# A change to a kernel

A Trainium2 kernel in raw Bass. Each change is traced through the code before it is run; then its result is given, and at the end why.

## The inputs

From the reference program:

~~~python
kernel_name = 'mk_gnn_resnorm_d2_gnn_r32_d3fb3a'
~~~

The reference program's inputs, by name, type and shape:

~~~text
x: float32 [3125, 128]
src: int32 [103125]
dst: int32 [103125]
edge_attr_64: float32 [103125, 64]
edge_weight: float32 [103125]
L1_gnn_W_node: float32 [128, 128]
L1_gnn_W_edge: float32 [128, 64]
L1_gnn_a: float32 [4, 96]
~~~

## The kernel

This version passes the check below. Parts that the changes do not touch are left out, as marked.

~~~python
from contextlib import ExitStack
import numpy as np
import concourse.bass as bass
from concourse import mybir
F32, BF16, I32 = mybir.dt.float32, mybir.dt.bfloat16, mybir.dt.int32
ALU, ACT = mybir.AluOpType, mybir.ActivationFunctionType
AX = mybir.AxisListType
P = 128
N, D, E, DE = 3125, 128, 103125, 64
H, HD = 4, 32
NB = -(-N // P)
NL = N - (NB - 1) * P
NP = NB * P
NT = -(-E // P)
EL = E - (NT - 1) * P
TR = 7
RW = TR * P
RF, RL = divmod(E, RW)
RR = RF + 1
TP = RR * TR
BT = 2 * NB + 1
BTP = BT + 1
HT = BTP // 2
SLOTS = P * NB * BT
REC = 8
SG = 62
SH = SG // 2
NG = NT // SG
assert NG * SG == NT and RR <= P and BT == 51 and HT == 26
LAYERS = 3
EPS = 1e-5
BANK = 512
BPB = BANK // P
RING = 5
assert NB % RING == 0
def banks_of(n):
    return [list(range(s, min(s + BPB, n))) for s in range(0, n, BPB)]
def build(nc, x, src, dst, edge_attr, edge_weight, w_node, w_edge, att, out):
    ctx = ExitStack()
    slots = nc.dram_tensor("slots", (SLOTS + P, REC), F32, kind="Internal").ap()
    adj = nc.dram_tensor("adj", (NB, P, NP), F32, kind="Internal").ap()
    with ctx:
        def sb(name, shape, dt, c=ctx):
            return c.enter_context(nc.sbuf_tensor(name, shape, dt))
        def sem(name):
            return ctx.enter_context(nc.semaphore(name))
        ident = sb("ident", [P, P], F32)
        identb = sb("identb", [P, P], BF16)
        ones = sb("ones", [P, P], F32)
# ... lines 50 to 54 left out
        acc = sb("acc", [P, NB, D], F32)
        rec = sb("rec", [P, TP, REC], F32)
        slot_i = sb("slot_i", [P, TP], I32)
        st_rec = sb("st_rec", [P, 2, SH, REC], F32)
        st_slot = sb("st_slot", [P, 2, SH], I32)
        acat = sb("acat", [P, 3, H], F32)
        wn = sb("wn", [P, D], F32)
        we2 = sb("we2", [P, 2, DE], F32)
        wext = sb("wext", [P, D + 2 * H], F32)
        wedge = sb("wedge", [P, 2 * H], F32)
        with ExitStack() as c:
            src_i, dst_i, w_r = sb("src_i", [P, RW], I32, c), sb("dst_i", [P, RW], I32, c), sb("w_r", [P, RW], F32, c)
            ti = sb("ti", [P, 2, RW], I32, c)
            srcb, dstb = sb("srcb", [P, RW], F32, c), sb("dstb", [P, RW], F32, c)
            src1, dst1 = sb("src1", [P, RW], F32, c), sb("dst1", [P, RW], F32, c)
            same = sb("same", [P, RW], F32, c)
            tmp = sb("tmp", [P, 4, RW], F32, c)
            rank = sb("rank", [P, RW], F32, c)
            lasts = sb("lasts", [P, NB], F32, c)
# ... lines 74 to 94 left out
        with ExitStack() as c:
# ... lines 96 to 109 left out
            msp = sb("msp", [P, 3, H], BF16, c)
            emn = sb("emn", [P, H], F32, c)
            me = sb("me", [P, BTP, H], F32, c)
            ex = sb("ex", [P, BTP, H + 1], F32, c)
            msg = sb("msg", [P, 2, BPB, D], F32, c)
            hsp = sb("hsp", [P, NB, 3, D + 2 * H], BF16, c)
        st = sb("st", [P, 4, NB], F32)
        hx = ablk[:, 0:2, :].rearrange("p r n -> p (r n)")[:, 0:NB * (D + 2 * H)].rearrange("p (b n) -> p b n", b=NB)
        bank = [ctx.enter_context(nc.psum_tensor(f"bank{i}", [P, BANK], F32)) for i in range(8)]
        names = """consts clears ld_idx ld_w ld_x zeroed ea0 ea1 first_ready base_ready ahead_bc
            ahead_ready base_ps wt_ps wt_sb eaT_ps eaT_sb se_ps se_free rec_se place_ready place_ps place_sb
            place_free rec_ready staged armed half0 half1 landed need_ready edge_done
            r3a r3b r3_free0 r3_free1 oh_ready oh_used0 row_ps row_free row_sb diag_ps row_add adj_out
            a0 a1 a2 a3 a4 a_used0 a_used1 a_used2 a_used3 a_used4 stage_sb stage_free lay_ps lay_sb lay_T cur_sb
            x1_ready x1T_ps x1T_sb h_ps h_sb h_split
            r6_in r6_free s6_ready tr_ps tr_sb at_ps at_sb atT_ps z_sb zT_ps zs_sb v_ps m_sb emn_sb mg_ps arg_sb ex_sb
            hg_ps msg_sb msg_used num_free y_sb outs rs_var rs_std""".split()
        s = {n: sem(n) for n in names}
        e_rows = lambda t: t[0:RF * RW].rearrange("(r w) -> r w", w=RW)
# ... lines 129 to 131 left out
        def _(sp):
# ... lines 133 to 136 left out
            for h in range(H):
                sp.dma_start(acat[h * HD:(h + 1) * HD, :, h], att[h, :].rearrange("(k d) -> d k", k=3),
                             allow_slow_non_contiguous=True).then_inc(s["ld_w"], 16)
            sp.dma_start(wn[:, :], w_node).then_inc(s["ld_w"], 16)
            for k in range(2):
                sp.dma_start(we2[:, k, :], w_edge).then_inc(s["ld_w"], 16)
            def load_attr(g, buf, tiles=SH, last=0):
                view = edge_attr[bass.ds(g * (SG * P), SG * P), :] if not last else None
                if view is not None:
                    view = view.rearrange("(k u p) d -> k p u d", k=2, p=P)
                    for k in range(2):
                        sp.dma_start(ea[:, buf, :, k, :], view[k]).then_inc(s[f"ea{buf}"], 16)
                else:
                    e0 = g * SG * P
                    sp.dma_start(ea[:, buf, :, 0, :], edge_attr[e0:e0 + SH * P, :].rearrange("(u p) d -> p u d", p=P))\
                        .then_inc(s[f"ea{buf}"], 16)
                    e0 += SH * P
                    sp.dma_start(ea[:, buf, 0:SH - 1, 1, :],
                                 edge_attr[e0:e0 + (SH - 1) * P, :].rearrange("(u p) d -> p u d", p=P))\
                        .then_inc(s[f"ea{buf}"], 16)
                    e0 += (SH - 1) * P
                    sp.dma_start(ea[0:EL, buf, SH - 1, 1, :], edge_attr[e0:E, :]).then_inc(s[f"ea{buf}"], 16)
            load_attr(0, 0)
            load_attr(1, 1)
# ... lines 161 to 165 left out
            sp.dma_start(xs[0:NL, NB - 1, :], x[(NB - 1) * P:N, :]).then_inc(s["ld_x"], 16)
            sp.dma_start(slots[0:SLOTS, :].rearrange("(p j t) f -> p j (t f)", p=P, j=NB),
                         zrec[:, :].rearrange("p (o n) -> p o n", o=1).broadcast_to([P, NB, BT * REC]))\
                .then_inc(s["zeroed"], 16)
            sp.dma_start(slots[SLOTS:SLOTS + P, :], zrec[:, 0:REC]).then_inc(s["zeroed"], 16)
            with sp.Fori(1, NG // 2) as g2:
                for buf in range(2):
                    sp.wait_ge(s["eaT_ps"], (g2 * 2 + (buf - 1)) * -(-SH // BPB))
                    load_attr(g2 * 2 + buf, buf)
            sp.wait_ge(s["eaT_ps"], (NG - 2) * -(-SH // BPB))
            load_attr(NG - 1, 0, last=1)
            sp.wait_ge(s["landed"], 2 * NG + 2)
            sp.wait_ge(s["edge_done"], 2)
            all_slots = slots[0:SLOTS, :].rearrange("(p t) f -> p (t f)", p=P)
            with sp.Fori(0, NB) as j:
                for c in range(2):
                    sp.wait_ge(s[f"r3_free{c}"], j)
                    n = HT if c == 0 else HT - 1
                    sp.dma_start(r3[:, c, 0:n, :].rearrange("p t f -> p (t f)"),
                                 all_slots[:, bass.ds(j * (BT * REC) + c * HT * REC, n * REC)])\
                        .then_inc(s["r3a" if c == 0 else "r3b"], 16)
            sp.wait_ge(s["adj_out"], 16 * NB)
            with sp.Fori(0, LAYERS * NB // RING) as r:
                for u in range(RING):
                    sp.wait_ge(s[f"a_used{u}"], r)
                    sp.dma_start(ablk[:, u, :], adj[bass.ds((r % (NB // RING)) * RING + u, 1), :, :]
                                 .rearrange("o p n -> (o p) n")).then_inc(s[f"a{u}"], 16)
            sp.wait_ge(s["h_split"], 1)
            with sp.Fori(0, NB) as j:
                sp.wait_ge(s["r6_free"], j)
                sp.dma_start(r6[:, 0:BT, :].rearrange("p t f -> p (t f)"),
                             all_slots[:, bass.ds(j * (BT * REC), BT * REC)]).then_inc(s["r6_in"], 16)
            sp.wait_ge(s["y_sb"], 1)
            sp.dma_start(out[0:(NB - 1) * P, :].rearrange("(b p) d -> p b d", p=P), cur[:, 0:NB - 1, :])\
                .then_inc(s["outs"], 16)
            sp.dma_start(out[(NB - 1) * P:N, :], cur[0:NL, NB - 1, :]).then_inc(s["outs"], 16)
            sp.wait_ge(s["outs"], 32)
        @block.gpsimd
        def _(pool):
            pool.memset(src_i[:, :], -1).then_inc(s["clears"], 1)
            pool.memset(dst_i[:, :], NP - 1).then_inc(s["clears"], 1)
            pool.memset(acat[:, :, :], 0.0).then_inc(s["clears"], 1)
            pool.memset(zrec[:, :], 0.0).then_inc(s["clears"], 1)
            c = s["consts"]
            pool.memset(w_r[:, :], 0.0).then_inc(c, 1)
            pool.memset(ident[:, :], 0.0).then_inc(c, 1)
            pool.memset(identb[:, :], 0.0).then_inc(c, 1)
            pool.memset(ones[:, :], 1.0).then_inc(c, 1)
            pool.memset(upper[:, :], 1.0).then_inc(c, 1)
            pool.memset(xs[:, NB - 1, :], 0.0).then_inc(c, 1)
            pool.memset(trash[:, 1:2], 1.0).then_inc(c, 1)
            pool.memset(zerob[:, :], 0.0).then_inc(c, 1)
            pool.memset(rec[:, :, 3:4], 0.0).then_inc(c, 1)
            pool.wait_ge(c, 9)
            pool.affine_select(out=ident[:, :], in_=ident[:, :], compare_op=ALU.not_equal, fill=1.0, base=0,
                               pattern=[[-1, P]], channel_multiplier=1).then_inc(c, 1)
            pool.affine_select(out=identb[:, :], in_=identb[:, :], compare_op=ALU.not_equal, fill=1.0, base=0,
                               pattern=[[-1, P]], channel_multiplier=1).then_inc(c, 1)
            pool.affine_select(out=upper[:, :], in_=upper[:, :], compare_op=ALU.is_ge, fill=0.0, base=-1,
                               pattern=[[1, P]], channel_multiplier=-1).then_inc(c, 1)
            pool.affine_select(out=trash[:, 1:2], in_=trash[:, 1:2], compare_op=ALU.is_ge, fill=0.0, base=EL - 1,
                               pattern=[[0, 1]], channel_multiplier=-1).then_inc(c, 1)
            pool.iota(trash[:, 0:1], pattern=[[0, 1]], base=SLOTS, channel_multiplier=1,
                      allow_small_or_imprecise_dtypes=True).then_inc(c, 1)
            pool.iota(iota_n[:, :], pattern=[[1, P]], base=1, channel_multiplier=0,
                      allow_small_or_imprecise_dtypes=True).then_inc(c, 1)
            pool.iota(iota_nt[:, :, :], pattern=[[1, P], [0, BTP]], base=1, channel_multiplier=0,
                      allow_small_or_imprecise_dtypes=True).then_inc(c, 1)
            pool.wait_ge(s["zeroed"], 32)
            pool.wait_ge(s["rec_ready"], 1)
            pool.wait_ge(s["rec_se"], NG)
            with pool.Fori(0, NG) as g:
                for k in range(2):
                    half = s[f"half{k}"]
                    pool.wait_ge(half, g * (16 * SH))
                    pool.sem_inc(s["landed"], 1)
                    pool.tensor_copy(st_rec[:, k, :, :], rec[:, bass.ds(g * SG + k * SH, SH), :]).then_inc(s["staged"], 1)
                    pool.tensor_copy(st_slot[:, k, :], slot_i[:, bass.ds(g * SG + k * SH, SH)]).then_inc(s["staged"], 1)
                    pool.wait_ge(s["staged"], g * 4 + (2 * k + 2))
                    pool.sem_inc(s["armed"], 1)
                    for u in range(SH):
                        pool.indirect_dma_start(
                            out=slots, out_offset=bass.IndirectOffsetOnAxis(ap=st_slot[:, k, u:u + 1], axis=0),
                            in_=st_rec[:, k, u, :], in_offset=None).then_inc(half, 16)
            for k in range(2):
                pool.wait_ge(s[f"half{k}"], NG * 16 * SH)
                pool.sem_inc(s["landed"], 1)
        @block.tensor
        def _(pe):
            pe.wait_ge(s["consts"], 16)
            pe.wait_ge(s["ld_w"], 16 * (H + 3))
            pe.transpose(bank[0][:, 0:D], wn[:, :], ident[:, :])
            pe.matmul(bank[1][:, 0:2 * H], wn[:, :], acat[:, 0:2, :].rearrange("p k h -> p (k h)"),
                      start=True, stop=True)
            pe.matmul(bank[2][:, 0:H], we2[:, :, :].rearrange("p k d -> p (k d)"), acat[:, 2, :],
                      start=True, stop=True).then_inc(s["wt_ps"], 1)
            pe.wait_ge(s["first_ready"], 1)
            pe.matmul(bank[3][:, 0:P], ones[:, :], diag[:, :], start=True, stop=True).then_inc(s["ahead_bc"], 1)
            pe.wait_ge(s["ahead_ready"], 1)
            pe.matmul(bank[4][:, 0:NB], ahead[:, :], lasts[:, :], start=True, stop=True).then_inc(s["base_ps"], 1)
            pe.wait_ge(s["wt_sb"], 1)
            chunks = [list(range(u, min(u + BPB, SH))) for u in range(0, SH, BPB)]
            NC = len(chunks)
            def group(g, buf, load_count):
                pe.wait_ge(s[f"ea{buf}"], load_count)
                for ci in range(NC + 1):
                    if ci < NC:
                        r = ci % 2
                        pe.wait_ge(s["eaT_sb"], g * NC + (ci - 1) if ci else g * NC - 0)
                        for k, u in enumerate(chunks[ci]):
                            m = pe.transpose(bank[5 + r][:, k * P:(k + 1) * P],
                                             ea[:, buf, u, :, :].rearrange("p k d -> p (k d)"), ident[:, :])
                        m.then_inc(s["eaT_ps"], 1)
                    if ci >= 1:
                        if ci == 1:
                            pe.wait_ge(s["rec_se"], g)
                        pe.wait_ge(s["eaT_sb"], g * NC + ci)
                        for k, u in enumerate(chunks[ci - 1]):
                            m = pe.matmul(bank[7][:, u * 2 * H:(u + 1) * 2 * H],
                                          eaT[:, (ci - 1) % 2, k * P:(k + 1) * P], wedge[:, :], start=True, stop=True)
                m.then_inc(s["se_ps"], 1)
            with pe.Fori(0, NG // 2) as g2:
                for buf in range(2):
                    group(g2 * 2 + buf, buf, (g2 + 1) * 32)
            group(NG - 1, 0, NG // 2 * 32 + 48)
            pe.wait_ge(s["place_ready"], 1)
            for n in range(4 * TR):
                f, b = n // TR, n % TR
                if n >= 2:
                    pe.wait_ge(s["place_sb"], n - 1)
                a = (rank, w_r, src1, dst1)[f]
                pe.transpose(bank[n % 2][:, 0:P], a[:, b * P:(b + 1) * P], ident[:, :]).then_inc(s["place_ps"], 1)
            groups = banks_of(NB)
            with pe.Fori(0, NB) as j:
                for i in range(NB):
                    if i % BPB == 0:
                        pe.wait_ge(s["row_free"], j * len(groups) + i // BPB)
                    n = 0
                    for t in (2 * i, 2 * i + 1):
                        c, u = divmod(t, HT)
                        if u == 0:
                            pe.wait_ge(s["oh_ready"], j * 2 + (c + 1))
                        for k in range(3):
                            m = pe.matmul(bank[i // BPB][:, i % BPB * P:(i % BPB + 1) * P], oh_d[:, c, :, u],
                                          oh_w[:, c, k, :, u], start=(n == 0), stop=(n == 5))
                            n += 1
                    if i == groups[i // BPB][-1]:
                        m.then_inc(s["row_ps"], 1)
                    elif 2 * i + 1 == HT - 1:
                        m.then_inc(s["oh_used0"], 1)
                pe.wait_ge(s["row_add"], j)
                for k in range(3):
                    m = pe.matmul(bank[7][:, 0:P], oh_d[:, 1, :, BT - 1 - HT], oh_w[:, 1, k, :, BT - 1 - HT],
                                  start=(k == 0), stop=(k == 2))
                m.then_inc(s["diag_ps"], 1)
            with pe.Fori(0, LAYERS) as l:
                pe.wait_ge(s["row_sb"], NB * len(groups))
                pe.wait_ge(s["cur_sb"], l * len(groups) + 1)
                for g, bs in enumerate(groups):
                    pe.matmul(bank[g][:, 0:len(bs) * P], zerob[:, 0:P], zerob[:, 0:len(bs) * P], start=True, stop=False)
                with pe.Fori(0, NB // RING) as r:
                    for u in range(RING):
                        pe.wait_ge(s[f"a{u}"], (l * (NB // RING) + r + 1) * 16)
                        pe.wait_ge(s["stage_sb"], l * NB + r * RING + (u + 1))
                        for g, bs in enumerate(groups):
                            w = len(bs) * P
                            m = pe.matmul(bank[g][:, 0:w], stage[:, u, :], ablk[:, u, g * BANK:g * BANK + w],
                                          start=False, stop=False)
                        m.then_inc(s[f"a_used{u}"], 1)
                for g, bs in enumerate(groups):
                    m = pe.matmul(bank[g][:, 0:len(bs) * P], zerob[:, 0:P], zerob[:, 0:len(bs) * P], start=False, stop=True)
                    m.then_inc(s["lay_ps"], 1)
                for g, bs in enumerate(groups):
                    pe.wait_ge(s["lay_sb"], l * len(groups) + (g + 1))
                    for k, b in enumerate(bs):
                        m = pe.transpose(bank[g][:, k * P:(k + 1) * P], curT[:, b * P:(b + 1) * P], ident[:, :])
# ... lines 342 to 347 left out
            W = D + 2 * H
            for b in range(NB):
                g, k = divmod(b, 3)
                if k == 0:
                    pe.wait_ge(s["x1T_sb"], len(groups))
                    if g >= 8:
                        pe.wait_ge(s["h_sb"], g - 7)
                m = pe.matmul(bank[g % 8][:, k * W:(k + 1) * W], curT[:, b * P:(b + 1) * P], wext[:, :],
                              start=True, stop=True)
                if k == 2 or b == NB - 1:
                    m.then_inc(s["h_ps"], 1)
            pe.wait_ge(s["h_split"], 1)
            NQ = BTP // BPB
            with pe.Fori(0, NB) as j:
                pe.wait_ge(s["num_free"], j)
                pe.wait_ge(s["s6_ready"], j + 1)
                for n in range(2 * NQ):
                    q, k = divmod(n, 2)
                    if n >= 4:
                        pe.wait_ge(s["tr_sb"], j * (2 * NQ) + (n - 3))
                    for v in range(BPB):
                        t = BPB * q + v
                        if k == 0:
                            m = pe.transpose(bank[n % 4][:, v * P:(v + 1) * P], d6[:, t, :], ident[:, :])
                        else:
                            m = pe.transpose(bank[n % 4][:, 0:BANK // 2].bitcast(BF16)[:, v * P:(v + 1) * P],
                                             s6[:, :, t], identb[:, :])
                    m.then_inc(s["tr_ps"], 1)
                for t in range(BT):
                    if t % BPB == 0:
                        pe.wait_ge(s["tr_sb"], j * (2 * NQ) + (2 * (t // BPB) + 2))
                    o = bank[4 + t // 40][:, t % 40 * 3 * H:(t % 40 + 1) * 3 * H]
                    hs = hsp[:, t // 2, :, :] if t < BT - 1 else hsp[:, bass.ds(j, 1), :, :].rearrange("p o k n -> p (o k) n")
# ... lines 381 to 404 left out
                for q in range(NQ + 1):
# ... lines 406 to 416 left out
                    if q >= 1:
                        pe.wait_ge(s["msg_sb"], j * NQ + q)
                        for v in range(BPB):
                            t = BPB * (q - 1) + v
                            if t < BT:
                                pe.matmul(bank[5][:, 0:D], d6[:, t, :], msg[:, (q - 1) % 2, v, :],
                                          start=(t == 0), stop=(t == BT - 1))
                                m = pe.matmul(bank[6][:, 0:H + 1], d6[:, t, :], ex[:, t, :],
                                              start=(t == 0), stop=(t == BT - 1))
                        m.then_inc(s["msg_used"], 1)
        @block.scalar
        def _(act):
            act.wait_ge(s["wt_ps"], 1)
            act.copy(wext[:, 0:D], bank[0][:, 0:D])
            act.copy(wext[:, D:D + 2 * H], bank[1][:, 0:2 * H])
            act.mul(wedge[:, :], ones[:, 0:2 * H], 0.0)
            act.drain()
            act.copy(wedge[0:DE, 0:H], bank[2][0:DE, 0:H])
            act.copy(wedge[DE:2 * DE, H:2 * H], bank[2][DE:2 * DE, 0:H])
            act.drain()
            act.nop().then_inc(s["wt_sb"], 1)
            NC = -(-SH // BPB)
            def group(g):
                for ci in range(NC):
                    act.wait_ge(s["eaT_ps"], g * NC + (ci + 1))
                    w = (min(SH, BPB * (ci + 1)) - BPB * ci) * P
                    act.copy(eaT[:, ci % 2, 0:w], bank[5 + ci % 2][:, 0:w]).then_inc(s["eaT_sb"], 1)
                act.wait_ge(s["se_ps"], g + 1)
                act.copy(rec[:, bass.ds(g * SG, SG), H:2 * H].rearrange("p (k u) f -> p u k f", k=2),
                         bank[7][:, 0:SH * 2 * H].rearrange("p (u k f) -> p u k f", k=2, f=H)).then_inc(s["rec_se"], 1)
            with act.Fori(0, NG // 2) as g2:
                for b in range(2):
                    group(g2 * 2 + b)
            group(NG - 1)
            act.nop().then_inc(s["edge_done"], 1)
            groups = banks_of(NB)
            with act.Fori(0, NB) as j:
                act.wait_ge(s["adj_out"], j * 16)
                for g, bs in enumerate(groups):
                    act.wait_ge(s["row_ps"], j * len(groups) + (g + 1))
                    act.copy(arow[:, g * BANK:g * BANK + len(bs) * P], bank[g][:, 0:len(bs) * P])
                    act.drain()
                    act.nop().then_inc(s["row_free"], 1)
                    act.nop().then_inc(s["row_sb"], 1)
                act.wait_ge(s["row_add"], j + 1)
                act.dma_start(adj[bass.ds(j, 1), :, :].rearrange("o p n -> (o p) n"), arow[:, :])\
                    .then_inc(s["adj_out"], 16)
            with act.Fori(0, LAYERS) as l:
                act.wait_ge(s["cur_sb"], l * len(groups) + 1)
                with act.Fori(0, NB // RING) as r:
                    for u in range(RING):
                        act.wait_ge(s[f"a_used{u}"], l * (NB // RING) + r)
                        act.copy(stage[:, u, :], cur[:, bass.ds(r * RING + u, 1), :].rearrange("p o n -> p (o n)"))\
                            .then_inc(s["stage_sb"], 1)
                for g, bs in enumerate(groups):
                    act.wait_ge(s["lay_ps"], l * len(groups) + (g + 1))
                    act.copy(curT[:, g * BANK:g * BANK + len(bs) * P], bank[g][:, 0:len(bs) * P]).then_inc(s["lay_sb"], 1)
            act.wait_ge(s["rs_var"], 1)
            act.activation(st[:, 2, :], st[:, 1, :], ACT.Sqrt).then_inc(s["rs_std"], 1)
            for g, bs in enumerate(groups):
                act.wait_ge(s["x1T_ps"], g + 1)
                act.copy(curT[:, g * BANK:g * BANK + len(bs) * P], bank[g][:, 0:len(bs) * P]).then_inc(s["x1T_sb"], 1)
            W = D + 2 * H
            for g in range(-(-NB // 3)):
                n = min(NB, 3 * g + 3) - 3 * g
                act.wait_ge(s["h_ps"], g + 1)
                act.copy(hx[:, 3 * g:3 * g + n, :].rearrange("p b n -> p (b n)"), bank[g % 8][:, 0:n * W]).then_inc(s["h_sb"], 1)
            act.wait_ge(s["h_split"], 1)
            NQ = BTP // BPB
            with act.Fori(0, NB) as j:
                act.wait_ge(s["num_free"], j)
                for n in range(2 * NQ):
                    q, k = divmod(n, 2)
                    act.wait_ge(s["tr_ps"], j * (2 * NQ) + (n + 1))
                    if k == 0:
                        act.copy(dT[:, BPB * q:BPB * (q + 1), :].rearrange("p t n -> p (t n)"), bank[n % 4][:, :])\
                            .then_inc(s["tr_sb"], 1)
                    else:
                        act.copy(sT[:, BPB * q:BPB * (q + 1), :].rearrange("p t n -> p (t n)"),
                                 bank[n % 4][:, 0:BANK // 2].bitcast(BF16)).then_inc(s["tr_sb"], 1)
                act.wait_ge(s["m_sb"], j + 1)
# ... lines 498 to 500 left out
            act.wait_ge(s["rs_var"], 2)
            act.activation(st[:, 2, :], st[:, 1, :], ACT.Sqrt).then_inc(s["rs_std"], 1)
        @block.vector
        def _(dve):
            def norm(dest, a, part):
                mean, var, std = st[:, 0, :], st[:, 1, :], st[:, 2, :]
                wide = lambda v: v.rearrange("p (b o) -> p b o", o=1).broadcast_to([P, NB, D])
# ... lines 508 to 516 left out
                dve.drain()
                dve.tensor_scalar(var, var, 1.0 / D, EPS, ALU.mult, ALU.add)
                dve.drain()
                dve.nop().then_inc(s["rs_var"], 1)
                dve.wait_ge(s["rs_std"], part)
                dve.reciprocal(st[:, 3, :], std)
                dve.drain()
                dve.tensor_tensor(dest, a, wide(st[:, 3, :]), ALU.mult)
                dve.drain()
            dve.wait_ge(s["ld_idx"], 64)
            dve.wait_ge(s["consts"], 16)
            dve.tensor_single_scalar(ti[:, 0, :], dst_i[:, :], 7, op=ALU.arith_shift_right)
            dve.tensor_single_scalar(ti[:, 1, :], src_i[:, :], 7, op=ALU.arith_shift_right)
            dve.drain()
            dve.tensor_copy(dstb[:, :], ti[:, 0, :])
            dve.tensor_copy(srcb[:, :], ti[:, 1, :])
            dve.drain()
            dve.tensor_scalar(diag[:, :], ident[:, :], dstb[:, 0:1], None, ALU.mult)
            dve.drain()
            dve.nop().then_inc(s["first_ready"], 1)
            dve.tensor_single_scalar(ti[:, 0, :], dst_i[:, :], P - 1, op=ALU.bitwise_and)
            dve.tensor_single_scalar(ti[:, 1, :], src_i[:, :], P - 1, op=ALU.bitwise_and)
# ... lines 539 to 554 left out
            dve.drain()
            dve.nop().then_inc(s["ahead_ready"], 1)
            dve.wait_ge(s["base_ps"], 1)
            dve.tensor_copy(base[:, :], bank[4][:, 0:NB])
# ... lines 559 to 592 left out
            dve.drain()
            dve.nop().then_inc(s["place_ready"], 1)
            for n in range(4 * TR):
                f, b = n // TR, n % TR
# ... lines 597 to 599 left out
            dve.drain()
            dve.tensor_copy(fix[:, 0:1], slot_i[:, NT - 1:NT])
            dve.drain()
            dve.tensor_tensor(fix[:, 1:2], fix[:, 0:1], trash[:, 0:1], ALU.subtract)
            dve.drain()
            dve.tensor_tensor(fix[:, 0:1], fix[:, 1:2], trash[:, 1:2], ALU.mult)
            dve.drain()
            dve.tensor_tensor(slot_i[:, NT - 1:NT], fix[:, 0:1], trash[:, 0:1], ALU.add)
            dve.drain()
            dve.nop().then_inc(s["rec_ready"], 1)
            dve.nop().then_inc(s["edge_done"], 1)
            dve.wait_ge(s["edge_done"], 2)
            dve.memset(r3[:, 1, HT - 1:HT, :], 0.0)
            iota_h = iota_nt[:, :, 0:HT]
            tall = lambda a: a.rearrange("p (o t) -> p o t", o=1).broadcast_to([P, P, HT])
            def one_hots(j, c):
                dve.wait_ge(s["r3a" if c == 0 else "r3b"], j * 16 + 16)
                r = r3[:, c, :, :]
                dve.tensor_copy(loc[:, c, 0, :], r[:, :, 1])
# ... lines 619 to 622 left out
                dve.drain()
                dve.nop().then_inc(s[f"r3_free{c}"], 1)
                dve.tensor_copy(wsp[:, c, 1, :], wres[:, c, 0, :])
                dve.drain()
                dve.tensor_tensor(wres[:, c, 1, :], wres[:, c, 0, :], wsp[:, c, 1, :], ALU.subtract)
                dve.drain()
                dve.tensor_copy(wsp[:, c, 2, :], wres[:, c, 1, :])
                dve.wait_ge(s["oh_used0" if c == 0 else "diag_ps"], j)
                dve.tensor_tensor(oh_s[:, c, :, :], iota_h, tall(loc[:, c, 0, :]), ALU.is_equal)
                dve.tensor_tensor(oh_d[:, c, :, :], iota_h, tall(loc[:, c, 1, :]), ALU.is_equal)
# ... lines 633 to 635 left out
                dve.drain()
                dve.nop().then_inc(s["oh_ready"], 1)
            def add_diagonal(j):
                dve.wait_ge(s["row_sb"], (j + 1) * len(banks_of(NB)))
                dve.wait_ge(s["diag_ps"], j + 1)
                a = arow[:, bass.ds(j * P, P)]
                dve.tensor_tensor(a, a, bank[7][:, 0:P], ALU.add)
                dve.drain()
                dve.nop().then_inc(s["row_add"], 1)
            one_hots(0, 0)
            one_hots(0, 1)
# ... lines 647 to 652 left out
            NGR = len(groups)
            dve.tensor_copy(cur[:, :, :], xs[:, :, :])
            dve.tensor_scalar(acc[:, :, :], xs[:, :, :], 2.0, None, ALU.mult)
            dve.drain()
            dve.nop().then_inc(s["cur_sb"], 1)
            for l in range(LAYERS):
                for g, bs in enumerate(groups):
# ... lines 660 to 664 left out
                    dve.drain()
                    dve.nop().then_inc(s["cur_sb"], 1)
            norm(cur[:, :, :], acc[:, :, :], 1)
            dve.nop().then_inc(s["x1_ready"], 1)
            dve.wait_ge(s["h_sb"], -(-NB // 3))
            for k in range(3):
# ... lines 671 to 680 left out
            dve.drain()
            dve.nop().then_inc(s["h_split"], 1)
            NQ = BTP // BPB
            RH = HT * H
            with dve.Fori(0, NB) as j:
# ... lines 686 to 693 left out
                dve.drain()
                dve.nop().then_inc(s["s6_ready"], 1)
                dve.wait_ge(s["at_ps"], j + 1)
                for lo, hi, b in ((0, 40, 4), (40, BT, 5)):
# ... lines 698 to 701 left out
                dve.drain()
                dve.nop().then_inc(s["r6_free"], 1)
                dve.scalar_tensor_tensor(out=sc[:, 0:BT, :], in0=sc2[:, 0:BT, :], scalar=0.2, in1=sc2[:, 0:BT, :],
                                         op0=ALU.mult, op1=ALU.max)
                dve.drain()
                dve.nop().then_inc(s["at_sb"], 1)
                dve.wait_ge(s["atT_ps"], j + 1)
                dve.tensor_copy(dlT[0:RH, :, :].rearrange("p k n -> p (k n)"), bank[6][0:RH, 2 * P:4 * P])
# ... lines 710 to 718 left out
                dve.drain()
                dve.nop().then_inc(s["z_sb"], 1)
                dve.wait_ge(s["zT_ps"], j + 1)
                dve.tensor_copy(zs[:, :, :].rearrange("p t h -> p (t h)"), bank[7][:, 0:BTP * H])
                dve.drain()
                dve.nop().then_inc(s["zs_sb"], 1)
                dve.wait_ge(s["v_ps"], j + 1)
                dve.tensor_reduce(mm[:, 0, :], bank[0][:, 0:BT * H].rearrange("p (t h) -> p h t", h=H), AX.X, ALU.max)
# ... lines 727 to 736 left out
                dve.drain()
                dve.nop().then_inc(s["m_sb"], 1)
                dve.wait_ge(s["mg_ps"], j + 1)
                for lo, hi, b in ((0, 40, 1), (40, BT, 2)):
# ... lines 741 to 744 left out
                dve.drain()
                dve.nop().then_inc(s["arg_sb"], 1)
                dve.wait_ge(s["ex_sb"], j + 1)
                for q in range(NQ):
# ... lines 749 to 752 left out
                    dve.tensor_tensor(
                        msg[:, q % 2, 0:n, :].rearrange("p t (h d) -> p t h d", h=H),
                        bank[3 + q % 2][:, 0:n * P].rearrange("p (t h d) -> p t h d", h=H, d=HD),
                        ex[:, BPB * q:BPB * q + n, 0:H].rearrange("p t (h o) -> p t h o", o=1).broadcast_to([P, n, H, HD]),
                        ALU.mult).then_inc(s["msg_sb"], 1)
                dve.wait_ge(s["msg_used"], (j + 1) * NQ)
                dve.wait_ge(s["emn_sb"], j + 1)
# ... lines 760 to 770 left out
                dve.drain()
                dve.nop().then_inc(s["num_free"], 1)
            dve.tensor_tensor(acc[:, :, :], acc[:, :, :], cur[:, :, :], ALU.add)
            dve.drain()
            norm(cur[:, :, :], acc[:, :, :], 2)
            dve.nop().then_inc(s["y_sb"], 1)
INPUTS = ["x", "src", "dst", "edge_attr_64", "edge_weight", "L1_gnn_W_node", "L1_gnn_W_edge", "L1_gnn_a"]
def kernel(**inputs):
# ... lines 779 to 782 left out
    for name in INPUTS:
        a = np.ascontiguousarray(inputs[name])
        arrays[f"in_{name}"] = a
        args.append(nc.dram_tensor(f"in_{name}", a.shape, mybir.dt.from_np(a.dtype), kind="ExternalInput").ap())
    out = nc.dram_tensor("out", (N, D), F32, kind="ExternalOutput").ap()
# ... lines 788 to 791 left out
~~~

## The check

Each version is built for the chip and then run in the instruction-level simulator with its race detector on. The run must end, and the outputs must be finite and agree with the reference within bounds. A version can fail by a data race, a semaphore race, a deadlock, NaN or inf, wrong values, a read of memory that it has not written, or a refusal by the build. The simulator fills memory that was never written with NaN and refuses most reads of bytes that still belong to an earlier tile.

## Change 1, to the kernel above

~~~diff
--- before.py
+++ after.py
@@ -62,6 +62,10 @@
         we2 = sb("we2", [P, 2, DE], F32)
         wext = sb("wext", [P, D + 2 * H], F32)
         wedge = sb("wedge", [P, 2 * H], F32)
+        st = sb("st", [P, 4, NB], F32)
+        upto = sb("upto", [P, NB], F32)
+        need_f = sb("need_f", [P, NB], F32)
+        need = sb("need", [P, NB], I32)
         with ExitStack() as c:
             src_i, dst_i, w_r = sb("src_i", [P, RW], I32, c), sb("dst_i", [P, RW], I32, c), sb("w_r", [P, RW], F32, c)
             ti = sb("ti", [P, 2, RW], I32, c)
@@ -113,12 +117,11 @@
             ex = sb("ex", [P, BTP, H + 1], F32, c)
             msg = sb("msg", [P, 2, BPB, D], F32, c)
             hsp = sb("hsp", [P, NB, 3, D + 2 * H], BF16, c)
-        st = sb("st", [P, 4, NB], F32)
         hx = ablk[:, 0:2, :].rearrange("p r n -> p (r n)")[:, 0:NB * (D + 2 * H)].rearrange("p (b n) -> p b n", b=NB)
         bank = [ctx.enter_context(nc.psum_tensor(f"bank{i}", [P, BANK], F32)) for i in range(8)]
         names = """consts clears ld_idx ld_w ld_x zeroed ea0 ea1 first_ready base_ready ahead_bc
             ahead_ready base_ps wt_ps wt_sb eaT_ps eaT_sb se_ps se_free rec_se place_ready place_ps place_sb
-            place_free rec_ready staged armed half0 half1 landed need_ready edge_done
+            place_free rec_ready staged armed half0 half1 landed need_ready upto_sb upto_ps edge_done
             r3a r3b r3_free0 r3_free1 oh_ready oh_used0 row_ps row_free row_sb diag_ps row_add adj_out
             a0 a1 a2 a3 a4 a_used0 a_used1 a_used2 a_used3 a_used4 stage_sb stage_free lay_ps lay_sb lay_T cur_sb
             x1_ready x1T_ps x1T_sb h_ps h_sb h_split
@@ -174,12 +177,13 @@
                     load_attr(g2 * 2 + buf, buf)
             sp.wait_ge(s["eaT_ps"], (NG - 2) * -(-SH // BPB))
             load_attr(NG - 1, 0, last=1)
-            sp.wait_ge(s["landed"], 2 * NG + 2)
+            sp.wait_ge(s["need_ready"], 1)
             sp.wait_ge(s["edge_done"], 2)
             all_slots = slots[0:SLOTS, :].rearrange("(p t) f -> p (t f)", p=P)
             with sp.Fori(0, NB) as j:
+                sp.wait_ge(s["landed"], sp.value_load(need[0:1, bass.ds(j, 1)], min_val=1, max_val=2 * NG))
                 for c in range(2):
-                    sp.wait_ge(s[f"r3_free{c}"], j)
+                    sp.wait_ge(s[f"r3_free{c}"], j + 1)
                     n = HT if c == 0 else HT - 1
                     sp.dma_start(r3[:, c, 0:n, :].rearrange("p t f -> p (t f)"),
                                  all_slots[:, bass.ds(j * (BT * REC) + c * HT * REC, n * REC)])\
@@ -187,12 +191,12 @@
             sp.wait_ge(s["adj_out"], 16 * NB)
             with sp.Fori(0, LAYERS * NB // RING) as r:
                 for u in range(RING):
-                    sp.wait_ge(s[f"a_used{u}"], r)
+                    sp.wait_ge(s[f"a_used{u}"], r + 1)
                     sp.dma_start(ablk[:, u, :], adj[bass.ds((r % (NB // RING)) * RING + u, 1), :, :]
                                  .rearrange("o p n -> (o p) n")).then_inc(s[f"a{u}"], 16)
             sp.wait_ge(s["h_split"], 1)
             with sp.Fori(0, NB) as j:
-                sp.wait_ge(s["r6_free"], j)
+                sp.wait_ge(s["r6_free"], j + 1)
                 sp.dma_start(r6[:, 0:BT, :].rearrange("p t f -> p (t f)"),
                              all_slots[:, bass.ds(j * (BT * REC), BT * REC)]).then_inc(s["r6_in"], 16)
             sp.wait_ge(s["y_sb"], 1)
@@ -233,25 +237,31 @@
                       allow_small_or_imprecise_dtypes=True).then_inc(c, 1)
             pool.wait_ge(s["zeroed"], 32)
             pool.wait_ge(s["rec_ready"], 1)
-            pool.wait_ge(s["rec_se"], NG)
-            with pool.Fori(0, NG) as g:
+            def scatter(g, k):
+                pool.tensor_copy(st_rec[:, k, :, :], rec[:, bass.ds(g * SG + k * SH, SH), :]).then_inc(s["staged"], 1)
+                pool.tensor_copy(st_slot[:, k, :], slot_i[:, bass.ds(g * SG + k * SH, SH)]).then_inc(s["staged"], 1)
+                pool.wait_ge(s["staged"], g * 4 + (2 * k + 2))
+                pool.sem_inc(s["armed"], 1)
+                for u in range(SH):
+                    pool.indirect_dma_start(
+                        out=slots, out_offset=bass.IndirectOffsetOnAxis(ap=st_slot[:, k, u:u + 1], axis=0),
+                        in_=st_rec[:, k, u, :], in_offset=None).then_inc(s[f"half{k}"], 16)
+            pool.wait_ge(s["rec_se"], 2)
+            for k in range(2):
+                scatter(0, k)
+            with pool.Fori(1, NG) as g:
+                pool.wait_ge(s["rec_se"], g + 2)
                 for k in range(2):
-                    half = s[f"half{k}"]
-                    pool.wait_ge(half, g * (16 * SH))
+                    pool.wait_ge(s[f"half{k}"], g * (16 * SH))
                     pool.sem_inc(s["landed"], 1)
-                    pool.tensor_copy(st_rec[:, k, :, :], rec[:, bass.ds(g * SG + k * SH, SH), :]).then_inc(s["staged"], 1)
-                    pool.tensor_copy(st_slot[:, k, :], slot_i[:, bass.ds(g * SG + k * SH, SH)]).then_inc(s["staged"], 1)
-                    pool.wait_ge(s["staged"], g * 4 + (2 * k + 2))
-                    pool.sem_inc(s["armed"], 1)
-                    for u in range(SH):
-                        pool.indirect_dma_start(
-                            out=slots, out_offset=bass.IndirectOffsetOnAxis(ap=st_slot[:, k, u:u + 1], axis=0),
-                            in_=st_rec[:, k, u, :], in_offset=None).then_inc(half, 16)
+                    scatter(g, k)
             for k in range(2):
                 pool.wait_ge(s[f"half{k}"], NG * 16 * SH)
                 pool.sem_inc(s["landed"], 1)
         @block.tensor
         def _(pe):
+            for u in range(RING):
+                pe.sem_inc(s[f"a_used{u}"], 1)
             pe.wait_ge(s["consts"], 16)
             pe.wait_ge(s["ld_w"], 16 * (H + 3))
             pe.transpose(bank[0][:, 0:D], wn[:, :], ident[:, :])
@@ -271,23 +281,22 @@
                 for ci in range(NC + 1):
                     if ci < NC:
                         r = ci % 2
-                        pe.wait_ge(s["eaT_sb"], g * NC + (ci - 1) if ci else g * NC - 0)
+                        if ci:
+                            pe.wait_ge(s["eaT_sb"], g * NC + (ci - 1))
                         for k, u in enumerate(chunks[ci]):
                             m = pe.transpose(bank[5 + r][:, k * P:(k + 1) * P],
                                              ea[:, buf, u, :, :].rearrange("p k d -> p (k d)"), ident[:, :])
                         m.then_inc(s["eaT_ps"], 1)
                     if ci >= 1:
                         if ci == 1:
-                            pe.wait_ge(s["rec_se"], g)
+                            pe.wait_ge(s["rec_se"], g + 1)
                         pe.wait_ge(s["eaT_sb"], g * NC + ci)
                         for k, u in enumerate(chunks[ci - 1]):
                             m = pe.matmul(bank[7][:, u * 2 * H:(u + 1) * 2 * H],
                                           eaT[:, (ci - 1) % 2, k * P:(k + 1) * P], wedge[:, :], start=True, stop=True)
                 m.then_inc(s["se_ps"], 1)
-            with pe.Fori(0, NG // 2) as g2:
-                for buf in range(2):
-                    group(g2 * 2 + buf, buf, (g2 + 1) * 32)
-            group(NG - 1, 0, NG // 2 * 32 + 48)
+            for buf in range(2):
+                group(buf, buf, 32)
             pe.wait_ge(s["place_ready"], 1)
             for n in range(4 * TR):
                 f, b = n // TR, n % TR
@@ -295,11 +304,17 @@
                     pe.wait_ge(s["place_sb"], n - 1)
                 a = (rank, w_r, src1, dst1)[f]
                 pe.transpose(bank[n % 2][:, 0:P], a[:, b * P:(b + 1) * P], ident[:, :]).then_inc(s["place_ps"], 1)
+            pe.wait_ge(s["upto_sb"], 1)
+            pe.matmul(bank[2][:, 0:NB], ones[:, :], upto[:, :], start=True, stop=True).then_inc(s["upto_ps"], 1)
+            with pe.Fori(1, NG // 2) as g2:
+                for buf in range(2):
+                    group(g2 * 2 + buf, buf, (g2 + 1) * 32)
+            group(NG - 1, 0, NG // 2 * 32 + 48)
             groups = banks_of(NB)
             with pe.Fori(0, NB) as j:
                 for i in range(NB):
                     if i % BPB == 0:
-                        pe.wait_ge(s["row_free"], j * len(groups) + i // BPB)
+                        pe.wait_ge(s["row_free"], j * len(groups) + (i // BPB + 1))
                     n = 0
                     for t in (2 * i, 2 * i + 1):
                         c, u = divmod(t, HT)
@@ -313,7 +328,7 @@
                         m.then_inc(s["row_ps"], 1)
                     elif 2 * i + 1 == HT - 1:
                         m.then_inc(s["oh_used0"], 1)
-                pe.wait_ge(s["row_add"], j)
+                pe.wait_ge(s["row_add"], j + 1)
                 for k in range(3):
                     m = pe.matmul(bank[7][:, 0:P], oh_d[:, 1, :, BT - 1 - HT], oh_w[:, 1, k, :, BT - 1 - HT],
                                   start=(k == 0), stop=(k == 2))
@@ -359,7 +374,7 @@
             pe.wait_ge(s["h_split"], 1)
             NQ = BTP // BPB
             with pe.Fori(0, NB) as j:
-                pe.wait_ge(s["num_free"], j)
+                pe.wait_ge(s["num_free"], j + 1)
                 pe.wait_ge(s["s6_ready"], j + 1)
                 for n in range(2 * NQ):
                     q, k = divmod(n, 2)
@@ -426,6 +441,8 @@
                         m.then_inc(s["msg_used"], 1)
         @block.scalar
         def _(act):
+            act.sem_inc(s["rec_se"], 1)
+            act.sem_inc(s["row_free"], len(banks_of(NB)))
             act.wait_ge(s["wt_ps"], 1)
             act.copy(wext[:, 0:D], bank[0][:, 0:D])
             act.copy(wext[:, D:D + 2 * H], bank[1][:, 0:2 * H])
@@ -451,21 +468,21 @@
             act.nop().then_inc(s["edge_done"], 1)
             groups = banks_of(NB)
             with act.Fori(0, NB) as j:
-                act.wait_ge(s["adj_out"], j * 16)
                 for g, bs in enumerate(groups):
                     act.wait_ge(s["row_ps"], j * len(groups) + (g + 1))
                     act.copy(arow[:, g * BANK:g * BANK + len(bs) * P], bank[g][:, 0:len(bs) * P])
                     act.drain()
                     act.nop().then_inc(s["row_free"], 1)
                     act.nop().then_inc(s["row_sb"], 1)
-                act.wait_ge(s["row_add"], j + 1)
+                act.wait_ge(s["row_add"], j + 2)
                 act.dma_start(adj[bass.ds(j, 1), :, :].rearrange("o p n -> (o p) n"), arow[:, :])\
                     .then_inc(s["adj_out"], 16)
+                act.wait_ge(s["adj_out"], j * 16 + 16)
             with act.Fori(0, LAYERS) as l:
                 act.wait_ge(s["cur_sb"], l * len(groups) + 1)
                 with act.Fori(0, NB // RING) as r:
                     for u in range(RING):
-                        act.wait_ge(s[f"a_used{u}"], l * (NB // RING) + r)
+                        act.wait_ge(s[f"a_used{u}"], l * (NB // RING) + r + 1)
                         act.copy(stage[:, u, :], cur[:, bass.ds(r * RING + u, 1), :].rearrange("p o n -> p (o n)"))\
                             .then_inc(s["stage_sb"], 1)
                 for g, bs in enumerate(groups):
@@ -484,7 +501,7 @@
             act.wait_ge(s["h_split"], 1)
             NQ = BTP // BPB
             with act.Fori(0, NB) as j:
-                act.wait_ge(s["num_free"], j)
+                act.wait_ge(s["num_free"], j + 1)
                 for n in range(2 * NQ):
                     q, k = divmod(n, 2)
                     act.wait_ge(s["tr_ps"], j * (2 * NQ) + (n + 1))
@@ -523,6 +540,8 @@
                 dve.drain()
                 dve.tensor_tensor(dest, a, wide(st[:, 3, :]), ALU.mult)
                 dve.drain()
+            for n in ("r3_free0", "r3_free1", "r6_free", "row_add", "num_free"):
+                dve.sem_inc(s[n], 1)
             dve.wait_ge(s["ld_idx"], 64)
             dve.wait_ge(s["consts"], 16)
             dve.tensor_single_scalar(ti[:, 0, :], dst_i[:, :], 7, op=ALU.arith_shift_right)
@@ -607,6 +626,17 @@
             dve.tensor_tensor(slot_i[:, NT - 1:NT], fix[:, 0:1], trash[:, 0:1], ALU.add)
             dve.drain()
             dve.nop().then_inc(s["rec_ready"], 1)
+            for i in range(NB):
+                dve.tensor_scalar(tmp[:, i % 2, :], dstb[:, :], float(i), 0.0, ALU.is_le, ALU.add,
+                                  accum_out=upto[:, i:i + 1])
+                dve.drain()
+            dve.nop().then_inc(s["upto_sb"], 1)
+            dve.wait_ge(s["upto_ps"], 1)
+            dve.tensor_scalar(need_f[:, :], bank[2][:, 0:NB], 1.0 / (SH * P), 1.0, ALU.mult, ALU.add)
+            dve.drain()
+            dve.tensor_scalar(need[:, :], need_f[:, :], float(2 * NG), None, ALU.min)
+            dve.drain()
+            dve.nop().then_inc(s["need_ready"], 1)
             dve.nop().then_inc(s["edge_done"], 1)
             dve.wait_ge(s["edge_done"], 2)
             dve.memset(r3[:, 1, HT - 1:HT, :], 0.0)
~~~

### Trace

1. Hunks in order.
- `st` moves ahead of the scopes; `upto`, `need_f`, `need` are new, [P, NB].
- Semaphores `upto_sb`, `upto_ps` are new.
- SP replaces `landed >= 2*NG+2` by `need_ready` plus a per-block register wait; `r3_free*`, `a_used*`, `r6_free` thresholds rise by 1.
- Pool splits group 0 out of the loop and waits `rec_se` per group.
- PE adds credits to `a_used*`, drops the ci=0 wait on `eaT_sb`, raises `rec_se`, runs groups 0 and 1, then placement, then an `upto` matmul in bank 2, then the rest; `row_free`, `row_add`, `num_free` rise.
- ACT credits `rec_se` by 1 and `row_free` by `len(banks_of(NB))`; its `adj_out` wait moves to the loop end; `row_add`, `a_used*`, `num_free` rise.
- DVE credits five semaphores and computes `upto` and `need`.

2. Constants. NB = 25, groups = 7, NT = 806, SG = 62, SH = 31, NG = 13, NC = 8, RW = 896. `SH * P` = 3968 edges per half, 26 halves.

3. Does each credit match every printed wait? `r3_free{c}`: credit 1, plus one per `one_hots`; SP j=0 needs 1, j=1 needs 2 (block 0 consumed), j=24 needs 25. `r6_free` is the same. `num_free`: PE and ACT need 1 at j=0 and 25 at j=24. `a_used{u}`: credit 1, and SP at r=14 needs 15, i.e. 14 real uses; ACT needs l*5+r+1, equal to the old count plus credit. `row_free`: credit 7; PE at j=0 asks 1..7, at j=1, i//BPB=0 asks 8, the first real ACT release; at j=24 the last asks 175 of 182. Except for `row_free`, whose credit is 7 while its threshold rises by 1, every threshold shift equals its credit, and each credit is issued on the engine that makes that semaphore's later increments.

4. `row_add`: credit 1. PE asks j+1 before rewriting bank 7, so `add_diagonal(j-1)` is done. ACT asks j+2 before storing `arow`, so `add_diagonal(j)` is done. With j=0 that is 2 = credit + 1. The `adj_out` wait now sits after the DMA with j*16+16, so the next trip's copy into `arow` still follows the store. SP's final `16 * NB` is unchanged.

5. Removed wait `g * NC - 0`: is bank 5 still protected when group g starts? Chunk 6 of group g-1 used bank 5 and chunk 7 used bank 6. The ci=8 trip of group g-1 waits `eaT_sb >= (g-1)*8+8`, which is g*8, the removed value. At g=0 it was zero. That also holds across the placement block between groups 1 and 2.

6. `rec_se`: ACT credits 1 and adds one per group, total 14. PE group g waits g+1 before rewriting bank 7: g=1 needs 2, group 0's copy. Pool waits 2 before group 0, 3 before g=1, 14 before g=12. Group g has been copied into `rec` each time. The DVE-written columns and `slot_i` are covered by `rec_ready`. ACT's later writes land in other groups' columns.

7. Pool staging. Group 0 gives `staged` 2 and then 4; at g=1, k=0 the wait is 6. Reuse of `st_rec[:, k]` at g=1 waits `half{k} >= 496`, all 31 DMAs, with none of a later group issued on it. `landed` is incremented twice for each g=1..12 and twice at the end: 26. The old total was 28 because g=0 counted empty halves; the bound 2*NG = 26 matches.

8. What does `landed >= L` mean? Increments run half 0 of group 0, half 1 of group 0, and so on; tiles g*62+k*31 onward are consecutive edges. So L means the first L*3968 edges have landed. `upto[:, i]` counts edges with `dstb <= i`; ones.T @ upto sums over partitions. need = C/3968 + 1, converted to int. With truncation this is floor+1, at least the ceiling; with rounding to nearest, x=3.4 gives 4 and x=3.6 gives 5, also enough. Block 0, about 4125 edges, gives 2. Block 24 includes padding: `dst_i` filled with NP-1 gives `dstb` 24, C = 114688, 29.9, clamped to 26. Register bounds 1..26 hold. This relies on edges arriving ordered by destination; the `lasts`, `ahead`, first-`dstb` prefix scheme of the passing code points to that, though those lines are left out.

9. Can reading block j race with scatters still in flight? Later scatters target other destination blocks' cells or the trash rows at SLOTS. In the passing code 31 indirect DMAs of one half are already in flight together on the same DRAM tensor without ordering, so row addresses must be told apart. The zero fill is ordered through `zeroed` → Pool → `landed`. The r6 pass comes after block 24 was read, hence after 26.

10. New DVE operands. `tmp[:, i % 2, :]` is [P, 896] within [P, 4, RW]; `dstb` has the same shape; the accumulator is [P,1] F32 in SBUF. Each is followed by a drain. `tmp` is in the first scope, but nothing is loaded over that scope until `need_ready` or later on SP. Whether left-out lines rewrite `dstb` cannot be seen. `need` is written, drained and then signalled before `value_load`. The PSUM read of bank 2 has one PSUM input.

11. Bank 2: ACT's reads of it precede `wt_sb`, awaited by PE. DVE's read precedes `oh_ready`, so PE's row writes into bank 2 come later. Placement banks 0 and 1 were copied before `wt_sb` as well.

12. Deadlock? DVE waits `upto_ps`; PE reaches it after groups 0 and 1 (ea loads are unconditional), and placement needs DVE `place_ready` and `place_sb`, already given. ACT handles groups 0 and 1 and then waits on PE. SP's load for group 2 needs `eaT_ps >= 8`. Pool's `rec_se` advances afterwards. SP's ea loads precede its `need_ready` wait. No cycle.

13. Bank 7 at the phase change: before, last `rec_se` reached PE through Pool, `landed`, SP and DVE. Now `need[0]` is about 2, so that chain only proves an early group. The remaining path is ACT's `edge_done`, a nop issued after the last copy with no drain between. The Trainium skill's PSUM page says a trailing nop's increment is not a completion signal. PE's first diagonal write to bank 7 comes after SP's r3 DMA, DVE's one-hots and 150 matmuls, while the copy is 248 columns wide. By time the copy is over long before, so no collision is expected; as a formal edge it is the weak place.

14. Space: `st` was allocated after the scopes closed; moving it down with three 100-byte rows adds at least 700 bytes per partition under the scopes. The total cannot be formed from the printed lines.

15. Forecast. Counts, credits and slot thresholds all close, and no cycle appears. The riskiest new access is SP reading block j of `slots` while scatters run, closed by `sp.wait_ge(s["landed"], sp.value_load(need...))`. The undrained `edge_done` on bank 7 is the chief remaining doubt, as a possible data race. A pass is the likelier result.

Verdict before the run: it passes the check (chance of passing: 73 in 100).

### Result

The version failed with a data race.

~~~text
PsumBankConflict: PSUM bank conflict (core 0): PE WRITE(bank7) and the earlier Activation READ(bank7) both use PSUM bank 7, partitions 0-31, and nothing orders them: the earlier instruction is Activation instruction #122 and engine PE is only synchronized with Activation instructions through #121.
Prior Instruction I-2511 : ACT TensorCopy wait:S[se_ps]>=13 out=[dt.float32@rec_set+5956:[[6496, 128], [8, 31], [248, 2], [1, 4]]] in=[dt.float32@bank7_set:[[512, 128], [1, 248]]]  update:S[rec_se]++1
Current Instruction I-1410 :  PE Matmult wait:S[row_add]>=R[PE_tmp_1407] out=[dt.float32@bank7_set:[[512, 128], [1, 128]]] in=[dt.bfloat16@oh_w_set+10008:[[19968, 128], [26, 128]], dt.bfloat16@oh_d_set+3352:[[6656, 128], [26, 128]]] start_tensor_calc=True stop_tensor_calc=False tile_size=(128, 128) tile_position=(0, 0) 
~~~

## Trying a fix

Step 13 found this. ACT #122 is the last `rec_se` copy, reading `bank7` after `se_ps` >= 13; PE's first diagonal matmul is ordered only through #121. PE needs `rec_se` >= NG + 1 = 14, credit included: that wait names the copy's own completion, independent of `edge_done`.

~~~diff
--- before.py
+++ after.py
@@ -311,4 +311,5 @@
                     group(g2 * 2 + buf, buf, (g2 + 1) * 32)
             group(NG - 1, 0, NG // 2 * 32 + 48)
+            pe.wait_ge(s["rec_se"], NG + 1)
             groups = banks_of(NB)
             with pe.Fori(0, NB) as j:
~~~

The credit of 1 and thirteen copies make exactly 14, so the wait can end and covers the last read of bank 7. ACT needs only `se_ps` for that copy, which PE has already issued, so no cycle arises. Banks 5 and 6 are covered by `eaT_sb`. What remains is a later fault hidden by the first, above all in the reads of `slots` beside scatters for later blocks, or in left-out lines. A pass is likelier. Chance of passing: 80 in 100.

The patched version passed the check.

The patched version passed, so the added wait orders the last bank 7 copy before PE's diagonal write; it was not run on a chip. It cures the fault and keeps the change. It also holds the row matmuls in banks 0 to 6 behind that copy; the wait could instead stand before the diagonal matmuls, or an `act.drain()` before the `edge_done` nop, neither of which was run. No hunk was tested alone.

## Why change 1 failed

Before PE may rewrite a bank, it has to wait for an increment that shows the bank's last reader complete. Before the change, Pool waited for `rec_se` >= NG before any scatter and SP for `landed` >= 2*NG+2 before loading `r3`; PE inherited that through `r3a`, DVE and `oh_ready`. The Trainium skill's PSUM page says that two engines on one bank and quadrant at once collide. A chip thus lacks the guarantee too; whether the long path between would ever let them overlap is not run.

The trace in hindsight. Step 13 found the pair and the reason, then let time close it: "By time the copy is over long before, so no collision is expected; as a formal edge it is the weak place." The race detector asks for an ordering edge, and the printed waits with the undrained nop already showed none. Step 15 should have ranked this as certain to be reported, not as a doubt under a likely pass.

Step 4 counted the credit on `row_add` correctly but did not note that at j=0 that wait orders nothing on bank 7. Step 6 checked `rec_se` between groups but did not ask which wait covers the final copy's read. Step 8's ordering of edges by destination was inferred from names, not printed; the patched version keeps the lines that rely on it, and it passed.

To carry over. When a wait for all work is replaced by a per-block wait, find for each PSUM bank or buffer reused in the next phase the wait, direct or through other engines, that covers its last reader. Accept an increment that follows that reader's completion, such as one attached to it or to a later instruction that completes after it, or one following a wait or a drain that covers it, never elapsed time.
